# A change to a kernel

A Trainium2 kernel in Tile. Each change is traced through the code before it is run; then its result is given, and at the end why.

## The inputs

From the reference program:

~~~python
kernel_name = 'mk_adj_preln_d2_adj_512_cc55c8'
def setup_inputs(seed: int = 0):
    np.random.seed(seed)
    _w = jnp.asarray
    def _rec_inputs():
        import jax
        import jax.numpy as jnp
        _gk = jax.random.key(seed)
        x = -0.001547 + 1.001 * jax.random.normal(jax.random.fold_in(_gk, 1), (128, 128, 512), jnp.float32)
        _w = (1.0 + jnp.arange(128, dtype=jnp.float32)) ** -0.5
        _w = _w / _w.mean()
        _pij = jnp.clip(0.03125 * _w[:, None] * _w[None, :], 0.0, 1.0)
        _a = jax.random.uniform(jax.random.fold_in(_gk, 2), (128, 128)) < _pij
        _a = jnp.logical_or(_a, jnp.swapaxes(_a, -1, -2))
        _a = jnp.logical_or(_a, jnp.eye(128, dtype=bool))
        _af = _a.astype(jnp.float32)
        _af = _af * jax.random.uniform(jax.random.fold_in(_gk, 3), (128, 128), jnp.float32, 0.05, 0.237401)
        adj = _af
        return x, adj
    x, adj = _rec_inputs()
    def _L0_gnn_setup():
        import jax, jax.numpy as jnp
        import numpy as np
        key = jax.random.key(seed)
        k1, k2, k3, k4 = jax.random.split(key, 4)
        B, D, N = (4, 128, 512)
        scale = 1.0 / np.sqrt(2 * D)
        x = jax.random.normal(k1, (B, D, N), dtype=jnp.float32)
        W1 = jax.random.normal(k2, (D, D), dtype=jnp.float32) * scale
        W2 = jax.random.normal(k3, (D, D), dtype=jnp.float32) * scale
        b = jax.random.normal(k4, (D,), dtype=jnp.float32) * scale
        return {'x': x, 'W1': W1, 'W2': W2, 'b': b}
    _L0_gnn_all = _L0_gnn_setup()
    _L0_gnn_in = {k: v for k, v in _L0_gnn_all.items() if k in ('b', )}
    del _L0_gnn_all
    def _L1_gnn_setup():
        import jax, jax.numpy as jnp
        import numpy as np
        B, N, D = (4, 2048, 512)
        H, HD = (8, 64)
        key = jax.random.key(seed)
        ks = jax.random.split(key, 6)
        x = jax.random.normal(ks[0], (B, N, D), dtype=jnp.float32)
        adj = (jax.random.uniform(ks[1], (N, N)) < 0.1).astype(jnp.float32)
        adj = jnp.maximum(adj, jnp.eye(N, dtype=jnp.float32))
        s = 0.02
        Wq = jax.random.normal(ks[2], (D, H * HD), dtype=jnp.float32) * s
        Wk = jax.random.normal(ks[3], (D, H * HD), dtype=jnp.float32) * s
        Wv = jax.random.normal(ks[4], (D, H * HD), dtype=jnp.float32) * s
        bq = jnp.zeros((H * HD,), dtype=jnp.float32)
        bk = jnp.zeros((H * HD,), dtype=jnp.float32)
        bv = jnp.zeros((H * HD,), dtype=jnp.float32)
        return {'x': x, 'adj': adj, 'Wq': Wq, 'bq': bq, 'Wk': Wk, 'bk': bk, 'Wv': Wv, 'bv': bv}
    _L1_gnn_all = _L1_gnn_setup()
    _L1_gnn_in = {k: v for k, v in _L1_gnn_all.items() if k in ('Wq', 'bq', 'Wk', 'bk', 'Wv', 'bv', )}
    del _L1_gnn_all
    return {
        "x": x,
        "adj": adj,
        "L0_gnn_b": _L0_gnn_in["b"],
        "L1_gnn_Wq": _L1_gnn_in["Wq"],
        "L1_gnn_bq": _L1_gnn_in["bq"],
        "L1_gnn_Wk": _L1_gnn_in["Wk"],
        "L1_gnn_bk": _L1_gnn_in["bk"],
        "L1_gnn_Wv": _L1_gnn_in["Wv"],
        "L1_gnn_bv": _L1_gnn_in["bv"],
    }
~~~

## The kernel

This version passes the check below.

~~~python
from contextlib import ExitStack
import concourse.bass as bass
import concourse.tile as tile
from concourse import mybir
from concourse.masks import make_identity
from concourse._compat import with_exitstack
F32 = mybir.dt.float32
I32 = mybir.dt.int32
AF = mybir.ActivationFunctionType
ALU = mybir.AluOpType
AX = mybir.AxisListType
PSUM = bass.MemoryType.PSUM
P = 128
G = 4
H, HD = 8, 64
HE = HD + 1
NC = 4
Q = 32
NQ = P // Q
EPS = 1e-5
SUM_LO, SUM_HI = 1e-25, 1e25
def general(ctx, tc, x, b0_sb, bq_sb, bk_sb, bv_sb, w, W, adj_sb, adjT, ident, mhalf, out):
    nc = tc.nc
    for name in "qkv":
        nc.sync.dma_start(W[name], w[name].rearrange("(c p) f -> p c f", p=P))
    B, D, N = x.shape
    sb = ctx.enter_context(tc.tile_pool(name="gen", bufs=1))
    ps = ctx.enter_context(tc.tile_pool(name="gen_ps", bufs=1, space=PSUM))
    mask = sb.tile([P, D], F32, name="g_mask")
    nc.vector.tensor_scalar(mask, adj_sb, 0.0, -1e9, op0=ALU.is_equal, op1=ALU.mult)
    mask_h = mask.unsqueeze(1).to_broadcast([P, H, D])
    with tc.For_i(0, B) as b:
        xt = sb.tile([P, N], F32, name="g_x")
        nc.sync.dma_start(xt, x[bass.ds(b, 1)].rearrange("b p n -> p (b n)"))
        st = sb.tile([P, 6], F32, name="g_st")
        mv = sb.tile([P, 2], F32, name="g_mv")
        nc.vector.bn_stats(st, xt)
        nc.vector.bn_aggr(mv, st)
        ve = sb.tile([P, 1], F32, name="g_ve")
        nc.vector.tensor_scalar_add(ve, mv[:, 1:2], EPS)
        rstd = sb.tile([P, 1], F32, name="g_rstd")
        nc.gpsimd.tensor_tensor(rstd, ve, mhalf, op=ALU.pow)
        hn = sb.tile([P, N], F32, name="g_hn")
        nc.vector.tensor_scalar(hn, xt, mv[:, 0:1], 0.0, op0=ALU.subtract, op1=ALU.max)
        nc.scalar.activation(hn, hn, AF.Copy, scale=rstd)
        ph = ps.tile([P, NC, D], F32, name="g_ph")
        for c in range(NC):
            nc.tensor.transpose(ph[:, c, :], hn[:, c * P : (c + 1) * P], ident)
        hT = sb.tile([P, NC, D], F32, name="g_hT")
        nc.scalar.copy(hT, ph)
        pa = ps.tile([P, N], F32, name="g_pa")
        nc.tensor.matmul(pa, adjT, hn, start=True, stop=True)
        amax = sb.tile([P, 1], F32, name="g_amax")
        nc.vector.reduce_max(amax, pa, axis=AX.X)
        c_sb = sb.tile([P, 1], F32, name="g_c")
        nc.vector.tensor_scalar(c_sb, amax, b0_sb, 0.0, op0=ALU.add, op1=ALU.max)
        qkT = []
        for name, bias, scale in (("q", bq_sb, HD ** -0.5), ("k", bk_sb, 1.0)):
            t = sb.tile([P, NC, D], F32, name=f"g_{name}T")
            for f in range(NC):
                pp = ps.tile([P, D], F32, name="g_pp")
                for c in range(NC):
                    nc.tensor.matmul(
                        pp, W[name][:, c, f * P : (f + 1) * P], hT[:, c, :],
                        start=(c == 0), stop=(c == NC - 1),
                    )
                nc.vector.tensor_scalar(
                    t[:, f, :], pp, bias[:, f : f + 1], scale, op0=ALU.add, op1=ALU.mult
                )
            qkT.append(t)
        pv = ps.tile([P, N], F32, name="g_pa")
        for c in range(NC):
            nc.tensor.matmul(
                pv, hT[:, c, :], W["v"][:, c, :], start=(c == 0), stop=(c == NC - 1)
            )
        v = sb.tile([P, N], F32, name="g_v")
        nc.vector.tensor_add(v, pv, bv_sb)
        psc = ps.tile([P, 2, NC, D], F32, name="g_psc")
        for f in range(NC):
            for j in range(2):
                r = slice(j * HD, (j + 1) * HD)
                nc.tensor.matmul(
                    psc[:, j, f, :], qkT[0][r, f, :], qkT[1][r, f, :], start=True, stop=True
                )
        w = sb.tile([P, H, D], F32, name="g_w")
        nc.vector.tensor_tensor(
            w, psc.rearrange("p j f d -> p (j f) d"), mask_h, op=ALU.add
        )
        nmax = sb.tile([P, H], F32, name="g_nmax")
        nc.vector.tensor_reduce(nmax, w, axis=AX.X, op=ALU.max, negate=True)
        ssum = sb.tile([P, H], F32, name="g_ssum")
        for h in range(H):
            nc.scalar.activation(
                w[:, h, :], w[:, h, :], AF.Exp, bias=nmax[:, h : h + 1],
                accum_out=ssum[:, h : h + 1],
            )
        rs = sb.tile([P, 2, NC], F32, name="g_rs")
        nc.vector.reciprocal(rs.rearrange("p j f -> p (j f)"), ssum)
        wT = sb.tile([P, H, D], F32, name="g_wT")
        for half in range(2):
            pw = ps.tile([P, NC, D], F32, name="g_ph")
            for f in range(NC):
                nc.tensor.transpose(pw[:, f, :], w[:, half * NC + f, :], ident)
            nc.vector.tensor_copy(wT[:, half * NC : (half + 1) * NC, :], pw)
        pav = ps.tile([P, NC, 2, HD], F32, name="g_pav")
        for j in range(2):
            for f in range(NC):
                h = 2 * f + j
                nc.tensor.matmul(
                    pav[:, f, j, :], wT[:, j * NC + f, :], v[:, h * HD : (h + 1) * HD],
                    start=True, stop=True,
                )
        o = sb.tile([P, NC, 2, HD], F32, name="g_o")
        nc.vector.tensor_tensor(
            o, pav,
            rs.rearrange("p j f -> p f j").unsqueeze(3).to_broadcast([P, NC, 2, HD]),
            op=ALU.mult,
        )
        y = sb.tile([P, N], F32, name="g_y")
        nc.vector.scalar_tensor_tensor(
            y, xt, c_sb, o.rearrange("p f j d -> p (f j d)"), op0=ALU.add, op1=ALU.add
        )
        nc.sync.dma_start(out[bass.ds(b, 1)].rearrange("b p n -> p (b n)"), y)
@with_exitstack
def tile_adj_preln_d2(
    ctx: ExitStack,
    tc: tile.TileContext,
    x: bass.AP,
    adj: bass.AP,
    b0: bass.AP,
    wq: bass.AP,
    bq: bass.AP,
    wk: bass.AP,
    bk: bass.AP,
    wv: bass.AP,
    bv: bass.AP,
    out: bass.AP,
):
    nc = tc.nc
    B, D, N = x.shape
    NG = B // G
    T = G * D
    HT2 = T // 2
    const = ctx.enter_context(tc.tile_pool(name="const", bufs=1))
    adj_sb = const.tile([P, D], F32, name="adj_sb")
    W = {n: const.tile([P, NC, N], F32, name=f"w{n}_sb") for n in "qkv"}
    WS = {n: const.tile([P, 4, 2, N // 2], F32, name=f"s{n}_sb") for n in "qkv"}
    WB = {
        n: const.tile([P, 4 if n == "v" else 3, 4, P], F32, name=f"ss{n}_sb") for n in "qkv"
    }
    b0_sb = const.tile([P, 1], F32, name="b0_sb")
    bq_sb = const.tile([P, NC], F32, name="bq_sb")
    bk_sb = const.tile([P, NC], F32, name="bk_sb")
    bv_sb = const.tile([P, N], F32, name="bv_sb")
    ident = const.tile([P, P], F32, name="ident")
    mhalf = const.tile([P, 1], F32, name="mhalf")
    adjT = const.tile([P, D], F32, name="adjT")
    live = const.tile([P, D], F32, name="live")
    RS = const.tile([P, B, H], F32, name="RS")
    ones = const.tile([P, 1], F32, name="ones")
    flag = const.tile([1, 1], I32, name="flag")
    V = const.tile([P, G, H, HE], F32, name="v")
    U = const.tile([P, 3, 2, N // 2], F32, name="u")
    T7 = const.tile([P, 2, N // 2], F32, name="t7")
    def fast(ctx):
        xpool = ctx.enter_context(tc.tile_pool(name="xpool", bufs=7))
        proj = ctx.enter_context(tc.tile_pool(name="proj", bufs=2))
        one = ctx.enter_context(tc.tile_pool(name="one", bufs=1))
        work = ctx.enter_context(tc.tile_pool(name="work", bufs=4))
        stat = ctx.enter_context(tc.tile_pool(name="stat", bufs=6))
        ps = ctx.enter_context(tc.tile_pool(name="ps", bufs=1, space=PSUM))
        CNT, w_of, O = [], {}, {}
        X, HN, TB, HT, HB, H2, QT, KT, C, AMAX, WA, RSTD, NMR, PR = ({} for _ in range(14))
        def bank(k):
            return ps.tile([P, 512], F32, name=f"bk{k}")
        def x_of(b):
            return X[b // 2][:, b % 2, :]
        def load(p):
            X[p] = xpool.tile([P, 2, N], F32, name="xp")
            nc.sync.dma_start(X[p], x[2 * p : 2 * p + 2].rearrange("b p n -> p b n"))
        def load_w(eng, name, h):
            src = dict(q=wq, k=wk, v=wv)[name]
            eng.dma_start(
                W[name][:, 2 * h : 2 * h + 2, :],
                src[2 * h * P : (2 * h + 2) * P].rearrange("(c p) f -> p c f", p=P),
            )
        nc.vector.memset(mhalf, -0.5)
        nc.scalar.dma_start(adj_sb, adj)
        for p in range(2):
            X[p] = xpool.tile([P, 2, N], F32, name="xp")
        for i in range(G):
            nc.sync.dma_start(x_of(i), x[i])
        nc.scalar.activation(live[:, 0:1], mhalf, AF.Copy)
        for name in "qkv":
            for h in range(2):
                load_w(nc.sync, name, h)
        nc.gpsimd.dma_start(b0_sb, b0.rearrange("(p o) -> p o", o=1))
        nc.gpsimd.dma_start(bq_sb, bq.rearrange("(c p) -> p c", p=P), allow_slow_non_contiguous=True)
        nc.gpsimd.dma_start(bk_sb, bk.rearrange("(c p) -> p c", p=P), allow_slow_non_contiguous=True)
        nc.gpsimd.dma_start(bv_sb, bv.rearrange("(o f) -> o f", o=1).to_broadcast([P, N]))
        for p in range(2, 5):
            load(p)
        make_identity(nc, ident)
        nc.gpsimd.memset(ones, 1.0)
        nc.gpsimd.memset(V[:, :, :, HD:HE], 1.0)
        pt = bank(0)
        nc.tensor.transpose(pt[:, :D], adj_sb, ident)
        nc.scalar.copy(adjT, pt[:, :D])
        live_h = live.unsqueeze(1).to_broadcast([P, NC, D])
        def norm(m):
            g, i = divmod(m, G)
            if i == 0:
                HT[g] = proj.tile([P, G, NC, D], F32, name="hT")
                AMAX[g] = stat.tile([P, G], F32, name="amax")
                C[g] = stat.tile([P, G], F32, name="c")
            if m < G:
                if m == 0:
                    O[0] = one.tile([P, G, N], F32, name="o")
                HN[m] = O[0][:, m]
            else:
                HN[m] = work.tile([P, N], F32, name="hn", bufs=3)
            st = stat.tile([P, 6], F32, name="st")
            mv = stat.tile([P, 2], F32, name="mv")
            nc.vector.bn_stats(st, x_of(m))
            nc.vector.bn_aggr(mv, st)
            ve = stat.tile([P, 1], F32, name="ve")
            nc.vector.tensor_scalar_add(ve, mv[:, 1:2], EPS)
            rstd = RSTD[m] = stat.tile([P, 1], F32, name="rstd")
            nc.gpsimd.tensor_tensor(rstd, ve, mhalf, op=ALU.pow)
            nmr = NMR[m] = stat.tile([P, 1], F32, name="nmr")
            nc.gpsimd.tensor_scalar(nmr, mv[:, 0:1], rstd, -1.0, op0=ALU.mult, op1=ALU.mult)
        def norm_act(m):
            HN[m] = work.tile([P, N], F32, name="hn", bufs=3)
            neg = stat.tile([P, 1], F32, name="neg", bufs=2)
            sq = stat.tile([P, 1], F32, name="sq", bufs=2)
            nc.scalar.activation(HN[m], x_of(m), AF.Copy, scale=-1.0 / N, accum_out=neg)
            nc.scalar.activation(HN[m], x_of(m), AF.Square, bias=neg, accum_out=sq)
            ve = stat.tile([P, 1], F32, name="ve")
            nc.gpsimd.tensor_scalar(ve, sq, 1.0 / N, EPS, op0=ALU.mult, op1=ALU.add)
            rstd = RSTD[m] = stat.tile([P, 1], F32, name="rstd")
            nc.gpsimd.tensor_tensor(rstd, ve, mhalf, op=ALU.pow)
            nmr = NMR[m] = stat.tile([P, 1], F32, name="nmr")
            nc.gpsimd.tensor_tensor(nmr, neg, rstd, op=ALU.mult)
        def norm_end(m, bv=True):
            nc.scalar.activation(HN[m], x_of(m), AF.Relu, scale=RSTD[m], bias=NMR[m])
            if m >= G and bv:
                add_bv(m)
        def add_bv(m):
            x_m = x_of(m)
            nc.gpsimd.tensor_tensor(x_m, x_m, bv_sb, op=ALU.add)
        def blocks(m):
            g, i = divmod(m, G)
            if i % 2 == 0:
                TB[g] = proj.tile([P, NQ, 2, NC, Q], F32, name="tb")
            nc.vector.transpose(
                TB[g][:, :, i % 2], HN[m].rearrange("p (c q n) -> p q c n", c=NC, q=NQ)
            )
        def move(m):
            g, i = divmod(m, G)
            if i % 2 == 1:
                for a in range(NQ):
                    for q in range(NQ):
                        nc.sync.dma_start(
                            HT[g][q * Q : (q + 1) * Q, i - 1 : i + 1, :, a * Q : (a + 1) * Q],
                            TB[g][a * Q : (a + 1) * Q, q],
                        )
        def transposes(m):
            g, i = divmod(m, G)
            ph = bank(3 + i % 2).rearrange("p (c d) -> p c d", c=NC)
            for c in range(NC):
                nc.tensor.transpose(ph[:, c], HN[m][:, c * P : (c + 1) * P], ident)
            nc.scalar.copy(HT[g][:, i], ph)
        def adjacency(m):
            g, i = divmod(m, G)
            pa = bank(7 if g > 0 else 5 + i % 2)
            nc.tensor.matmul(pa, adjT, HN[m], start=True, stop=True)
            nc.vector.reduce_max(AMAX[g][:, i : i + 1], pa, axis=AX.X)
            if i == G - 1:
                nc.vector.tensor_scalar(C[g], AMAX[g], b0_sb, 0.0, op0=ALU.add, op1=ALU.max)
        def h_quarters(g):
            if g in HB:
                return
            t = HT[g]
            t1 = t[:, 2:4, 0:2]
            if g == 0:
                t1 = one.tile([P, 4, D], F32, name="h23").rearrange("p (t c) d -> p t c d", t=2)
            HB[g] = dict(
                t1=t1,
                b11=t[:, 0:2, 0:2], b12=t[:, 2:4, 0:2], b21=t[:, 0:2, 2:4], b22=t[:, 2:4, 2:4]
            )
        def h_sum(g, k):
            o, a, b = ("t3 b22 b12", "t1 b12 b11", "t2 b22 t1", "t4 b21 t2")[k].split()
            h_quarters(g)
            if o != "t1":
                HB[g][o] = one.tile([P, 2, 2, D], F32, name=f"hs{k}")
            nc.vector.tensor_sub(HB[g][o], HB[g][a], HB[g][b])
        def h_blocks(g, k):
            h_quarters(g)
            b = HB[g]["t4 b22 b21 t1 t3".split()[k]].rearrange("p t c d -> p c t d")
            t = one.tile([P, 4, D], F32, name=f"h2{k}")
            H2[g, k] = [t[:, e] for e in range(4)]
            for o, x, y in (
                (t[:, 0:2], b[:, :, 1], b[:, 0]),
                (t[:, 2], b[:, 1, 1], t[:, 0]),
                (t[:, 3], b[:, 1, 0], t[:, 2]),
            ):
                nc.gpsimd.tensor_tensor(o, x, y, op=ALU.subtract)
        def w_blocks(n, k):
            if k < 3:
                return [WB[n][:, k, e] for e in range(4)]
            if k == 3:
                a = WA[n]["a21"]
                return [a[:, e // 2, e % 2 * P : (e % 2 + 1) * P] for e in range(4)]
            if n == "v":
                return [WB[n][:, 3, e] for e in range(4)]
            return [WA[n][a][:, 0, P : 2 * P] for a in "a22 s4 a12 s1".split()]
        def weight_blocks(eng, n, ks=(3, 2, 0, 1, 4)):
            for k in ks:
                a = WA[n]["a22 s4 a12 s1 s3".split()[k]].rearrange("p c (o f) -> p o c f", o=2)
                s = w_blocks(n, k)
                for o, x, op, y in (
                    (s[0], a[:, 1, 0], ALU.add, a[:, 1, 1]),
                    (s[2], s[0], ALU.subtract, a[:, 0, 0]),
                    (s[1], a[:, 0, 0], ALU.subtract, a[:, 1, 0]),
                    (s[3], a[:, 0, 1], ALU.subtract, s[2]),
                ):
                    eng.tensor_tensor(o, x, y, op=op)
        def weight_sum(eng, n, k):
            if k == 0:
                w = W[n]
                WA[n] = dict(
                    a11=w[:, 0:2, 0:HT2], a21=w[:, 0:2, HT2:N],
                    a12=w[:, 2:4, 0:HT2], a22=w[:, 2:4, HT2:N],
                    **{f"s{j + 1}": WS[n][:, j] for j in range(4)},
                )
            o, a, op, b = ("s1 a21 + a22", "s2 s1 - a11", "s3 a11 - a21", "s4 a12 - s2")[k].split()
            eng.tensor_tensor(
                WA[n][o], WA[n][a], WA[n][b], op=ALU.add if op == "+" else ALU.subtract
            )
        def weight_sums(eng, n):
            for k in range(4):
                weight_sum(eng, n, k)
        class Products:
            def __init__(self, g, n):
                self.g, self.n = g, n
                self.run, self.five = {}, {}
                self.k0 = 3 if n == "q" else 0
                if n == "q":
                    QT[g] = one.tile([P, NC, T], F32, name="qT")
                elif n == "k":
                    KT[g] = one.tile([P, NC, T], F32, name="kT")
                o_t = "(o d) -> p {} o t d" if n == "v" else "(t d) -> p {} o t d"
                r = "t" if n == "v" else "o"
                self.bk = lambda x: x.rearrange(f"p {r} " + o_t.format(""), d=D)
            def dst(self, f, t):
                if self.n == "v":
                    return V[:, 2 * t : 2 * t + 2, 4 * f : 4 * f + 4, 0:HD]
                o = (QT if self.n == "q" else KT)[self.g]
                return o[:, 2 * f : 2 * f + 2, t * HT2 : (t + 1) * HT2]
            def view(self, ap):
                return ap.rearrange("p r (h d) -> p r h d", d=HD) if self.n == "v" else ap
            def mm(self, bank, a, b, first=False, parts=range(4)):
                a, b = WA[self.n][a], HB[self.g][b]
                for i in parts:
                    r, c = divmod(i, 2)
                    if self.n == "v":
                        lhs, rhs = b[:, r, c], a[:, c]
                    else:
                        lhs, rhs = a[:, c, r * P : (r + 1) * P], b[:, :, c]
                    nc.tensor.matmul(
                        bank[:, r, :], lhs, rhs, start=first and i == 0, stop=i == 3,
                        skip_group_check=True,
                    )
            def bank(self, k):
                return bank(self.k0 + k).rearrange("p (r n) -> p r n", r=2)
            def biased(self, out, bank, f):
                if self.n == "v":
                    nc.scalar.copy(out, self.view(bank))
                    return
                bias = bq_sb if self.n == "q" else bk_sb
                for r in range(2):
                    nc.scalar.activation(
                        out[:, r], bank[:, r], AF.Identity,
                        bias=bias[:, 2 * f + r : 2 * f + r + 1],
                    )
            def more(self, to, what):
                nc.vector.tensor_tensor(to, to, what, op=ALU.add)
            def p1(self):
                self.a = self.bank(0)
                self.mm(self.a, "a11", "b11", True)
                self.u = U
                nc.scalar.copy(self.u[:, 0], self.a)
                if self.n == "v":
                    nc.scalar.copy(self.u[:, 1], self.a)
                else:
                    self.biased(self.u[:, 1], self.a, 1)
            def add_pf(self, out, bank, f):
                if self.n == "v":
                    nc.vector.tensor_tensor(out, bank, self.u[:, 0], op=ALU.add)
                    return
                bias = bq_sb if self.n == "q" else bk_sb
                for r in range(2):
                    nc.vector.scalar_tensor_tensor(
                        out[:, r], bank[:, r], bias[:, 2 * f + r : 2 * f + r + 1],
                        self.u[:, 0, r], op0=ALU.add, op1=ALU.add,
                    )
            def add(self, out, bank, more):
                nc.vector.tensor_tensor(out, self.view(bank), self.view(more), op=ALU.add)
            def p6a(self, parts=range(4)):
                if 0 in parts:
                    self.b = self.bank(1)
                self.mm(self.b, "s2", "t2", True, parts)
            def end6(self):
                self.add_pf(self.u[:, 2], self.b, 0)
            def p6(self):
                self.p6a()
                self.end6()
            def p2(self):
                self.mm(self.a, "a12", "b21")
                self.end2()
            def end2(self):
                self.biased(self.dst(0, 0), self.a, 0)
            def p7(self):
                self.mm(self.b, "s3", "t3")
                self.end7()
            def end7(self):
                self.add_pf(self.u[:, 0], self.b, 1)
            def p5(self):
                self.c = self.bank(2)
                self.mm(self.c, "s1", "t1", True)
                self.end5()
            def end5(self):
                self.add(self.dst(1, 1), self.c, self.u[:, 0])
            def p4(self):
                self.mm(self.b, "a22", "t4")
                self.end4()
            def end4(self):
                self.add(self.dst(1, 0), self.b, self.u[:, 1])
            def p3(self):
                self.mm(self.c, "s4", "b22")
                self.end3()
            def end3(self):
                self.add(self.dst(0, 1), self.c, self.u[:, 2])
            def parts_of(self, k):
                i = {4: 0, 3: 1, 2: 2, 5: 3, 7: 4}[k]
                a = WA[self.n]["a22 s4 a12 s1 s3".split()[i]].rearrange("p c (o f) -> p o c f", o=2)
                b = HB[self.g]["t4 b22 b21 t1 t3".split()[i]].rearrange("p t c d -> p c t d")
                return a, b, w_blocks(self.n, i), H2[self.g, i]
            def block_mm(self, out, w, h, start=False):
                lhs, rhs = (h, w) if self.n == "v" else (w, h)
                nc.tensor.matmul(out, lhs, rhs, start=start, stop=True, skip_group_check=True)
            def inner(self, k):
                x = self.bk({5: self.c, 3: self.c, 7: self.b, 4: self.b, 2: self.a}[k])
                a, b, s, t = self.parts_of(k)
                self.block_mm(x[:, 0, 0], a[:, 0, 1], b[:, 1, 0])
                self.block_mm(x[:, 0, 1], s[3], b[:, 1, 1])
                self.block_mm(x[:, 1, 0], a[:, 1, 1], t[3])
            def sums(self, k):
                if k == 5:
                    self.c = self.bank(2)
                    return self.scr[:, 1, 0], self.bk(self.c)[:, 1, 1]
                if k in (3, 4):
                    return self.scr[:, 0, 4 - k], self.scr[:, 1, 4 - k]
                i = {2: (2, 5), 7: (0, 3)}[k][self.n != "q"]
                x = bank(i)
                return x[:, 0:D], x[:, D : 2 * D]
            def first(self, k, start=False):
                if k == 5:
                    self.scr = bank(6).rearrange("p (m k d) -> p m k d", m=2, k=2)
                a, b, s, t = self.parts_of(k)
                self.run[k], self.five[k] = self.sums(k)
                self.block_mm(self.run[k], a[:, 0, 0], b[:, 0, 0], start)
                self.block_mm(self.five[k], s[0], t[0], k == 5)
            def sixth(self, k):
                a, b, s, t = self.parts_of(k)
                self.block_mm(self.run[k], s[2], t[2])
            def seventh(self, k):
                a, b, s, t = self.parts_of(k)
                self.block_mm(self.run[k], s[1], t[1])
            def more(self, to, what):
                while len(what.shape) < len(to.shape):
                    what = what.unsqueeze(1)
                nc.vector.tensor_tensor(to, to, what.to_broadcast(to.shape), op=ALU.add)
            def to(self, k, o, t):
                o_t = "(o d) -> p {} o t d" if self.n == "v" else "(t d) -> p {} o t d"
                r = "t" if self.n == "v" else "o"
                if k == 2:
                    d = self.dst(0, 0)
                    if self.n == "v":
                        return d.rearrange("p t (o h) d -> p o t h d", o=2)[:, o, t]
                    return d.rearrange("p o (t d) -> p o t d", t=2)[:, o, t]
                if k == 5:
                    return self.bk(self.u[:, 0])[:, o, t]
                if k == 7:
                    return self.t[:, o, t]
                u = self.u[:, 1:3]
                return u.rearrange(f"p k {r} " + o_t.format("k"), d=D)[:, :, o, t]
            def add_blocks(self, k, o, t, m):
                if k == 4:
                    what = self.scr[:, 1 if m == 5 else 0]
                    for i in range(2):
                        for j in range(2):
                            if (o == i or o == slice(0, 2)) and (t == j or t == slice(0, 2)):
                                to = self.to(4, i, j)
                                nc.vector.tensor_tensor(to, to, what, op=ALU.add)
                    return
                what = self.five[k] if m == 5 else self.run[k]
                if self.n == "v" and k == 2:
                    what = what.rearrange("p (h d) -> p h d", d=HD)
                self.more(self.to(k, o, t), what)
            def first_to(self, k):
                if k == 7:
                    self.t = self.bk(T7)
                    nc.scalar.copy(self.t[:, 0, 0], self.run[7])
                    nc.scalar.copy(self.t[:, :, 1], self.five[7].unsqueeze(1).to_broadcast([P, 2, D]))
                    return
                self.add_blocks(k, 0, 0, 1)
                if k == 5:
                    self.add_blocks(k, 0, 1, 5)
                else:
                    self.add_blocks(k, slice(0, 2), 1, 5)
            def sixth_to(self, k):
                self.add_blocks(k, 0, 1, 6)
            def terms7(self, i):
                u = self.u[:, i]
                nc.gpsimd.tensor_tensor(u, u, T7, op=ALU.add)
            def seventh_to(self, k):
                if k == 7:
                    nc.scalar.copy(self.t[:, 1, 0], self.run[7])
                    self.add_blocks(7, 1, 1, 7)
                    return
                self.add_blocks(k, 1, slice(0, 2), 7)
        def steps(p, tail):
            t = tail + [lambda: None] * 8
            return [
                [t[0], p.p1],
                [call(p.first, 5, True), call(p.first_to, 5), t[1], call(p.p6a, (0,)), call(p.first, 7, True), call(p.first_to, 7), call(p.p6a, (1,)), call(p.sixth, 5),
                 call(p.sixth_to, 5), call(p.p6a, (2,)), call(p.seventh, 5), call(p.seventh_to, 5),
                 call(p.sixth, 7), call(p.sixth_to, 7), call(p.p6a, (3,)), p.end6],
                [call(p.first, 2, True), call(p.seventh, 7), call(p.seventh_to, 7), call(p.terms7, 0), call(p.inner, 2), p.end2,
                 call(p.first, 4, True), call(p.first, 3), call(p.first_to, 2), call(p.first_to, 4), call(p.terms7, 1)],
                [call(p.inner, 7), p.end7, call(p.inner, 5)],
                [call(p.sixth, 2), call(p.sixth_to, 2), call(p.sixth, 4), call(p.sixth, 3), call(p.sixth_to, 4), p.end5],
                [call(p.inner, 4), call(p.seventh, 2), call(p.seventh_to, 2), call(p.inner, 3),
                 call(p.seventh, 4), call(p.seventh, 3), call(p.seventh_to, 4)],
            ]
        def later(p):
            return [p.end4, p.end3]
        def call(m, *a):
            return lambda: m(*a)
        def plain_q(t, f):
            if t == 0 and f == 0:
                QT[0] = one.tile([P, NC, T], F32, name="qT")
            h = HT[0][:, 2 * t : 2 * t + 2]
            pq = bank(2 * t + f).rearrange("p (r n) -> p r n", r=2)
            for r in range(2):
                for c in range(NC):
                    nc.tensor.matmul(
                        pq[:, r, :], W["q"][:, c, (2 * f + r) * P : (2 * f + r + 1) * P],
                        h[:, :, c], start=r == 0 and c == 0, stop=r == 1 and c == NC - 1,
                        skip_group_check=True,
                    )
            for r in range(2):
                k = 2 * f + r
                nc.scalar.activation(
                    QT[0][:, k, t * HT2 : (t + 1) * HT2], pq[:, r], AF.Identity,
                    bias=bq_sb[:, k : k + 1],
                )
        def spare_tile():
            t = proj.tile([P, NQ, 2, NC, Q], F32, name="tb")
            return t.rearrange("p a i c r -> p (a i c r)")
        def scores(g):
            for i in range(G):
                psc = [bank(2 * i + j).rearrange("p (f d) -> p f d", f=NC) for j in range(2)]
                for f in range(NC):
                    for j in range(2):
                        r = slice(j * HD, (j + 1) * HD)
                        nc.tensor.matmul(
                            psc[j][:, f, :],
                            KT[g][r, f, i * D : (i + 1) * D],
                            QT[g][r, f, i * D : (i + 1) * D],
                            start=True, stop=True,
                        )
                w = w_of[g * G + i] = work.tile([P, 2, NC, D], F32, name="w")
                for j in range(2):
                    nc.scalar.activation(w[:, j], psc[j], AF.Exp, scale=HD ** -0.5)
        def mask(eng, b, j):
            w = w_of[b]
            eng.tensor_tensor(w[:, j], w[:, j], live_h, op=ALU.mult)
        def apply(g, n_last=G):
            o = O[g] = one.tile([P, G, N], F32, name="o")
            parts = []
            for i in range(G):
                b = g * G + i
                w = w_of.pop(b)
                if i % n_last == 0:
                    last = bank(7 if i == 0 else 0)
                main = bank(3 + i)
                for h in range(H):
                    pav, c = (main, h * HE) if h < H - 1 else (last, i % n_last * HE)
                    for k in range(2):
                        r = slice(k * HD, (k + 1) * HD)
                        nc.tensor.matmul(
                            pav[r, c : c + HE], w[:, h % 2, h // 2, r], V[:, i, h, :],
                            start=True, stop=True,
                        )
                parts.append((
                    main[:, 0 : 7 * HE].rearrange("p (h e) -> p h e", e=HE),
                    RS[:, b, 0:7],
                    o[:, i, 0 : 7 * HD].rearrange("p (h d) -> p h d", d=HD),
                ))
                if i % n_last == n_last - 1:
                    i0 = i + 1 - n_last
                    parts.append((
                        last[:, 0 : n_last * HE].rearrange("p (i e) -> p i e", e=HE),
                        RS[:, b + 1 - n_last : b + 1, 7],
                        o[:, i0 : i + 1, 7 * HD : N],
                    ))
            for po, rs, oo in parts:
                nc.vector.reciprocal(rs, po[:, :, HD])
                nc.vector.tensor_tensor(
                    oo, po[:, :, 0:HD],
                    rs.unsqueeze(2).to_broadcast([P, rs.shape[1], HD]), op=ALU.mult,
                )
        def add_c(b):
            x_b = x_of(b)
            nc.scalar.activation(x_b, x_b, AF.Identity, bias=C[b // G][:, b % G : b % G + 1])
        def residual(b, eng=nc.vector):
            y = O[b // G][:, b % G]
            eng.tensor_tensor(y, x_of(b), y, op=ALU.add)
            nc.sync.dma_start(out[b], y)
        def count(b0, b1):
            r = RS[:, b0:b1].rearrange("p b h -> p (b h)")
            ok = (spare_tile() if b0 == 0 else live)[:, 0 : (b1 - b0) * H]
            cnt = const.tile([P, 1], F32, name=f"cnt{len(CNT)}")
            CNT.append(cnt)
            nc.vector.tensor_single_scalar(ok, r, SUM_LO, op=ALU.is_ge)
            nc.vector.scalar_tensor_tensor(
                ok, r, SUM_HI, ok, op0=ALU.is_le, op1=ALU.mult, accum_out=cnt
            )
        def next_norms(m):
            return {
                1: [(norm_end, m, False)], 3: [(norm_end, m + 1, False)],
                4: [(adjacency, m)],
                6: [(blocks, m)], 7: [(norm_act, m + 2)], 8: [(norm_end, m + 2, False)],
                9: [(adjacency, m + 1)], 10: [(blocks, m + 1), (move, m + 1)], 11: [(add_bv, m)], 13: [(norm_act, m + 3)],
                14: [(norm_end, m + 3, False), (add_bv, m + 1)], 15: [(add_bv, m + 2), (add_bv, m + 3)],
                16: [(adjacency, m + 2)],
            }
        with tc.manual_schedule():
            for m in range(G):
                norm(m)
                if m < 2:
                    norm_end(m)
            transposes(0)
            transposes(1)
            norm_end(2)
            norm_end(3)
            nc.vector.tensor_single_scalar(live, adjT, 0.0, op=ALU.not_equal)
            adjacency(0)
            adjacency(1)
            transposes(2)
            transposes(3)
            weight_sums(nc.gpsimd, "v")
            plain_q(0, 0)
            weight_sums(nc.vector, "k")
            for k in range(4):
                h_sum(0, k)
            adjacency(2)
            norm(G)
            norm_end(G)
            plain_q(0, 1)
            norm(G + 1)
            norm_end(G + 1)
            adjacency(3)
            plain_q(1, 0)
            blocks(G)
            blocks(G + 1)
            move(G + 1)
            plain_q(1, 1)
            k = Products(0, "k")
            more = {
                0: [(adjacency, G), (norm, G + 2), (norm_end, G + 2)],
                1: [(norm, G + 3), (norm_end, G + 3), (blocks, G + 2)],
                2: [(adjacency, G + 1)], 3: [(blocks, G + 3), (move, G + 3)],
                4: [(adjacency, G + 2)], 5: [(adjacency, G + 3)],
            }
            for s, p in enumerate((k.p1, k.p6, k.p2, k.p7, k.p5, k.p4, k.p3)):
                p()
                for f, m in more.get(s, ()):
                    f(m)
            weight_sums(nc.gpsimd, "q")
            weight_blocks(nc.gpsimd, "q")
            for g in range(NG):
                b = g * G
                if g > 0:
                    apply(g - 1)
                scores(g)
                part, tail = [], []
                for p in [Products(g, "v")] + [Products(g + 1, n) for n in "qk" if g + 1 < NG]:
                    if p.n == "v" and g in (0, NG - 1):
                        part += [
                            [p.p1], [p.p6], [p.p2], [p.p7], [p.p5], [p.p4, p.p3],
                        ]
                        continue
                    part += steps(p, tail)
                    tail = later(p)
                    if p.n == "k":
                        part[-1] += tail
                        tail = []
                todo = {s: [] for s in range(len(part))}
                def add(s, *what):
                    todo[s].append(what)
                m = b + 2 * G
                if g + 1 < NG:
                    if g > 0:
                        blocks(m - 2)
                        blocks(m - 1)
                        move(m - 1)
                        for i in range(G):
                            residual(b - G + i, nc.gpsimd)
                    if m < B:
                        norm(m)
                        norm(m + 1)
                    else:
                        count(0, b)
                    if 0 < g < NG - 1:
                        add(0, adjacency, m - 1)
                    for k, s in enumerate((3, 4, 4, 5)):
                        add(s, h_sum, g + 1, k)
                    for k, s in ((3, 4), (4, 4), (2, 5), (1, 5), (0, 5)):
                        add(s, h_blocks, g + 1, k)
                    if g + 2 < NG:
                        for s, l in next_norms(m).items():
                            for what in l:
                                add(s, *what)
                    for k, s in enumerate((8, 8, 9, 9, 10, 10, 14, 14)):
                        add(s, mask, nc.gpsimd, b + k // 2, k % 2)
                    if g + 2 < NG:
                        add(0, load, 2 * g + 5)
                    if g + 3 < NG:
                        add(8, load, 2 * g + 6)
                else:
                    for k, s in enumerate((0, 0, 0, 0, 2, 2, 3, 4)):
                        add(s, mask, nc.vector, b + k // 2, k % 2)
                    for i, s in enumerate((0, 0, 0, 1)):
                        add(s, residual, b - G + i)
                for i in range(G):
                    add((2, 5, 9, 15)[i] if g + 1 < NG else i + 1, add_c, b + i)
                if g == 0:
                    for s, k in enumerate((3, 2, 0, 1, 4)):
                        add(s, weight_blocks, nc.vector, "k", (k,))
                    add(4, weight_blocks, nc.gpsimd, "v", (3, 2))
                    add(15, weight_blocks, nc.gpsimd, "v", (0, 1, 4))
                    for i in range(G):
                        add(15, add_bv, i)
                for s, ps_ in enumerate(part):
                    for p in ps_:
                        p()
                    for f, *args in todo[s]:
                        f(*args)
            g = NG - 1
            apply(g, 2)
            count(B - 2 * G, B)
            for i in range(G):
                residual(g * G + i, nc.gpsimd if i < 2 else nc.vector)
            pc = bank(1)
            for k in range(2):
                nc.tensor.matmul(pc[0:1, 0:1], CNT[k], ones, start=k == 0, stop=k == 1)
            nc.scalar.copy(flag, pc[0:1, 0:1])
    with ExitStack() as c:
        fast(c)
    n_ok = nc.values_load(flag[0:1, 0:1])
    with tc.If(n_ok != B * D * H):
        with ExitStack() as c:
            w = dict(q=wq, k=wk, v=wv)
            general(c, tc, x, b0_sb, bq_sb, bk_sb, bv_sb, w, W, adj_sb, adjT, ident, mhalf, out)
_INS = [
    "x", "adj", "L0_gnn_b", "L1_gnn_Wq", "L1_gnn_bq", "L1_gnn_Wk", "L1_gnn_bk",
    "L1_gnn_Wv", "L1_gnn_bv",
]
_OUTS = [((128, 128, 512), "float32")]
def kernel(**inputs):
    import numpy as _np
    import concourse.bacc as _bacc
    import concourse.tile as _tile
    from concourse import mybir as _mybir
    from concourse.bass_utils import run_bass_kernel_spmd as _run
    nc = _bacc.Bacc("TRN2", target_bir_lowering=False, num_devices=1)
    arrays, args = {}, []
    for name in _INS:
        a = _np.ascontiguousarray(inputs[name])
        arrays[f"in_{name}_dram"] = a
        args.append(nc.dram_tensor(f"in_{name}_dram", a.shape, _mybir.dt.from_np(a.dtype), kind="ExternalInput").ap())
    for i, (shape, dtype) in enumerate(_OUTS):
        dt = _mybir.dt.from_np(_np.dtype(dtype))
        args.append(nc.dram_tensor(f"out_{i}_dram", shape, dt, kind="ExternalOutput").ap())
    with _tile.TileContext(nc) as tc:
        tile_adj_preln_d2(tc, *args)
    r = _run(nc, [arrays], core_ids=[0])
    got = tuple(r.results[0][f"out_{i}_dram"] for i in range(len(_OUTS)))
    return got[0]
~~~

## The check

Each version is built for the chip and then run in the instruction-level simulator with its race detector on. The run must end, and the outputs must be finite and agree with the reference within bounds. A version can fail by a data race, a semaphore race, a deadlock, NaN or inf, wrong values, a read of memory that it has not written, or a refusal by the build. The simulator fills memory that was never written with NaN and refuses most reads of bytes that still belong to an earlier tile. Tile gives a tile its slot at its first write; tiles of one tag take their slots in the order in which the code first writes them, while other ready work may be reordered; a deadlock over slots is found when the kernel is built. The race detector takes semaphore waits and drains, with what follows from them, as order. Queue order serves between TensorE's matmuls and transposes, except in the row-tile case below; on another engine it does not order a compute instruction's write after an earlier compute instruction's read, whatever the distance. It also counts as data races, when nothing orders them, two engines on one PSUM bank and 32-partition quadrant, reads included; two matmuls from different row tiles of one tiling mode into one bank and quadrant; and two Pool instructions in which different Q7 cores both read or both write the same 16 partitions, the cores being counted from each operand's start partition. A wait on an engine's compute instruction covers its earlier compute instructions. Most reads of SBUF or PSUM bytes last written under another tensor's name are refused, padding included.

## Change 1, to the kernel above

~~~diff
--- before.py
+++ after.py
@@ -270,13 +270,18 @@
             for c in range(NC):
                 nc.tensor.transpose(ph[:, c], HN[m][:, c * P : (c + 1) * P], ident)
             nc.scalar.copy(HT[g][:, i], ph)
-        def adjacency(m):
+        PA = {}
+        def product(m):
+            PA[m] = bank(7 if m >= G else 5 + m % 2)
+            nc.tensor.matmul(PA[m], adjT, HN[m], start=True, stop=True)
+        def maximum(m):
             g, i = divmod(m, G)
-            pa = bank(7 if g > 0 else 5 + i % 2)
-            nc.tensor.matmul(pa, adjT, HN[m], start=True, stop=True)
-            nc.vector.reduce_max(AMAX[g][:, i : i + 1], pa, axis=AX.X)
+            nc.vector.reduce_max(AMAX[g][:, i : i + 1], PA[m], axis=AX.X)
             if i == G - 1:
                 nc.vector.tensor_scalar(C[g], AMAX[g], b0_sb, 0.0, op0=ALU.add, op1=ALU.max)
+        def adjacency(m):
+            product(m)
+            maximum(m)
         def h_quarters(g):
             if g in HB:
                 return
@@ -294,16 +299,19 @@
             if o != "t1":
                 HB[g][o] = one.tile([P, 2, 2, D], F32, name=f"hs{k}")
             nc.vector.tensor_sub(HB[g][o], HB[g][a], HB[g][b])
-        def h_blocks(g, k):
+        def h_blocks(g, k, parts=range(3)):
             h_quarters(g)
             b = HB[g]["t4 b22 b21 t1 t3".split()[k]].rearrange("p t c d -> p c t d")
-            t = one.tile([P, 4, D], F32, name=f"h2{k}")
-            H2[g, k] = [t[:, e] for e in range(4)]
-            for o, x, y in (
+            if 0 in parts:
+                H2[g, k] = one.tile([P, 4, D], F32, name=f"h2{k}")
+            t = H2[g, k]
+            sums = (
                 (t[:, 0:2], b[:, :, 1], b[:, 0]),
                 (t[:, 2], b[:, 1, 1], t[:, 0]),
                 (t[:, 3], b[:, 1, 0], t[:, 2]),
-            ):
+            )
+            for i in parts:
+                o, x, y = sums[i]
                 nc.gpsimd.tensor_tensor(o, x, y, op=ALU.subtract)
         def w_blocks(n, k):
             if k < 3:
@@ -454,7 +462,7 @@
                 a, b, s, t = self.parts_of(k)
                 self.block_mm(x[:, 0, 0], a[:, 0, 1], b[:, 1, 0])
                 self.block_mm(x[:, 0, 1], s[3], b[:, 1, 1])
-                self.block_mm(x[:, 1, 0], a[:, 1, 1], t[3])
+                self.block_mm(x[:, 1, 0], a[:, 1, 1], t[:, 3])
             def sums(self, k):
                 if k == 5:
                     self.c = self.bank(2)
@@ -464,19 +472,27 @@
                 i = {2: (2, 5), 7: (0, 3)}[k][self.n != "q"]
                 x = bank(i)
                 return x[:, 0:D], x[:, D : 2 * D]
-            def first(self, k, start=False):
+            def first(self, k, start=False, m=None):
                 if k == 5:
                     self.scr = bank(6).rearrange("p (m k d) -> p m k d", m=2, k=2)
                 a, b, s, t = self.parts_of(k)
                 self.run[k], self.five[k] = self.sums(k)
-                self.block_mm(self.run[k], a[:, 0, 0], b[:, 0, 0], start)
-                self.block_mm(self.five[k], s[0], t[0], k == 5)
+                if k == 5:
+                    self.block_mm(self.five[k], s[0], t[:, 0], True)
+                if m != 1:
+                    self.block_mm(self.run[k], a[:, 0, 0], b[:, 0, 0], start)
+                if m != 0 and k != 5:
+                    self.block_mm(self.five[k], s[0], t[:, 0])
+            def first43(self):
+                for m in range(2):
+                    for k in (4, 3):
+                        self.first(k, k == 4 and m == 0, m)
             def sixth(self, k):
                 a, b, s, t = self.parts_of(k)
-                self.block_mm(self.run[k], s[2], t[2])
+                self.block_mm(self.run[k], s[2], t[:, 2])
             def seventh(self, k):
                 a, b, s, t = self.parts_of(k)
-                self.block_mm(self.run[k], s[1], t[1])
+                self.block_mm(self.run[k], s[1], t[:, 1])
             def more(self, to, what):
                 while len(what.shape) < len(to.shape):
                     what = what.unsqueeze(1)
@@ -530,22 +546,24 @@
                     self.add_blocks(7, 1, 1, 7)
                     return
                 self.add_blocks(k, 1, slice(0, 2), 7)
-        def steps(p, tail):
+        def steps(p, tail, mid):
             t = tail + [lambda: None] * 8
             return [
                 [t[0], p.p1],
-                [call(p.first, 5, True), call(p.first_to, 5), t[1], call(p.p6a, (0,)), call(p.first, 7, True), call(p.first_to, 7), call(p.p6a, (1,)), call(p.sixth, 5),
-                 call(p.sixth_to, 5), call(p.p6a, (2,)), call(p.seventh, 5), call(p.seventh_to, 5),
-                 call(p.sixth, 7), call(p.sixth_to, 7), call(p.p6a, (3,)), p.end6],
-                [call(p.first, 2, True), call(p.seventh, 7), call(p.seventh_to, 7), call(p.terms7, 0), call(p.inner, 2), p.end2,
-                 call(p.first, 4, True), call(p.first, 3), call(p.first_to, 2), call(p.first_to, 4), call(p.terms7, 1)],
-                [call(p.inner, 7), p.end7, call(p.inner, 5)],
-                [call(p.sixth, 2), call(p.sixth_to, 2), call(p.sixth, 4), call(p.sixth, 3), call(p.sixth_to, 4), p.end5],
-                [call(p.inner, 4), call(p.seventh, 2), call(p.seventh_to, 2), call(p.inner, 3),
-                 call(p.seventh, 4), call(p.seventh, 3), call(p.seventh_to, 4)],
+                [call(p.first, 5, True), call(p.first_to, 5), t[1], call(p.p6a, (0,)),
+                 call(p.first, 7, True), call(p.first_to, 7), call(p.p6a, (1, 2)),
+                 call(p.sixth, 5), call(p.sixth_to, 5), call(p.sixth, 7), call(p.sixth_to, 7),
+                 call(p.p6a, (3,)), call(p.seventh, 5), call(p.seventh_to, 5), p.end6],
+                [call(p.first, 2, True), call(p.seventh, 7), call(p.seventh_to, 7), call(p.terms7, 0), mid,
+                 call(p.inner, 2), p.end2, call(p.inner, 5), call(p.first43), call(p.first_to, 2),
+                 call(p.first_to, 4), call(p.terms7, 1)],
+                [call(p.inner, 7), p.end7, p.end5],
+                [call(p.sixth, 2), call(p.sixth_to, 2), call(p.sixth, 4), call(p.sixth, 3), call(p.sixth_to, 4)],
+                [call(p.inner, 4), call(p.inner, 3), call(p.seventh, 2), call(p.seventh, 4),
+                 call(p.seventh, 3), call(p.seventh_to, 2), call(p.seventh_to, 4), p.end4],
             ]
         def later(p):
-            return [p.end4, p.end3]
+            return [lambda: None, p.end3]
         def call(m, *a):
             return lambda: m(*a)
         def plain_q(t, f):
@@ -640,12 +658,13 @@
             )
         def next_norms(m):
             return {
-                1: [(norm_end, m, False)], 3: [(norm_end, m + 1, False)],
-                4: [(adjacency, m)],
-                6: [(blocks, m)], 7: [(norm_act, m + 2)], 8: [(norm_end, m + 2, False)],
-                9: [(adjacency, m + 1)], 10: [(blocks, m + 1), (move, m + 1)], 11: [(add_bv, m)], 13: [(norm_act, m + 3)],
-                14: [(norm_end, m + 3, False), (add_bv, m + 1)], 15: [(add_bv, m + 2), (add_bv, m + 3)],
-                16: [(adjacency, m + 2)],
+                1: [(norm_end, m, False)], 4: [(norm_end, m + 1, False)],
+                3: [(product, m)], 5: [(maximum, m)],
+                8: [(norm_act, m + 2)],
+                9: [(product, m + 1)], 10: [(blocks, m), (norm_end, m + 2, False), (norm_act, m + 3)], 11: [(blocks, m + 1), (move, m + 1), (maximum, m + 1)],
+                13: [(norm_end, m + 3, False), (blocks, m + 2)], 14: [],
+                15: [(product, m + 2)] + [(add_bv, m + i) for i in range(4)],
+                16: [(maximum, m + 2), (blocks, m + 3), (move, m + 3)],
             }
         with tc.manual_schedule():
             for m in range(G):
@@ -703,7 +722,12 @@
                             [p.p1], [p.p6], [p.p2], [p.p7], [p.p5], [p.p4, p.p3],
                         ]
                         continue
-                    part += steps(p, tail)
+                    mid = lambda: None
+                    if p.n == "q":
+                        mid = lambda: [
+                            h_blocks(g + 1, k, (i,)) for k, i in ((0, 1), (1, 1), (0, 2), (1, 2))
+                        ]
+                    part += steps(p, tail, mid)
                     tail = later(p)
                     if p.n == "k":
                         part[-1] += tail
@@ -714,9 +738,6 @@
                 m = b + 2 * G
                 if g + 1 < NG:
                     if g > 0:
-                        blocks(m - 2)
-                        blocks(m - 1)
-                        move(m - 1)
                         for i in range(G):
                             residual(b - G + i, nc.gpsimd)
                     if m < B:
@@ -728,13 +749,16 @@
                         add(0, adjacency, m - 1)
                     for k, s in enumerate((3, 4, 4, 5)):
                         add(s, h_sum, g + 1, k)
-                    for k, s in ((3, 4), (4, 4), (2, 5), (1, 5), (0, 5)):
-                        add(s, h_blocks, g + 1, k)
+                    for s, k, *i in (
+                        (4, 3, 0), (4, 4, 0), (4, 3, 1), (4, 4, 1), (5, 2, 0), (5, 2, 1), (5, 2, 2),
+                        (5, 0, 0), (5, 1, 0), (5, 3, 2), (5, 4, 2),
+                    ):
+                        add(s, h_blocks, g + 1, k, i)
                     if g + 2 < NG:
                         for s, l in next_norms(m).items():
                             for what in l:
                                 add(s, *what)
-                    for k, s in enumerate((8, 8, 9, 9, 10, 10, 14, 14)):
+                    for k, s in enumerate((8, 8, 9, 9, 10, 14, 14, 14)):
                         add(s, mask, nc.gpsimd, b + k // 2, k % 2)
                     if g + 2 < NG:
                         add(0, load, 2 * g + 5)
~~~

### Trace

1. Hunks in order.
 - `adjacency` splits into `product` (PSUM tag bk7 for m >= 4, else bk5/bk6) and `maximum`; the new dict `PA` holds the bank.
 - `h_blocks` takes `parts`; `H2[g, k]` is now the tile itself, not a list of slices (tags h20..h24, bufs 1).
 - `inner`, `first`, `sixth`, `seventh` index `t[:, e]`. `first` takes `m` and, for k = 5, issues the `five` matmul first. `first43` is new.
 - `steps` takes `mid`; inner 5, end5 and end4 move earlier; `later` keeps only end3.
 - `next_norms` has a new timetable (tags hn, tb, hT, bk7).
 - The loop builds `mid` for q, drops the leading `blocks`/`move`, spreads `h_blocks`, and shifts two mask entries.

2. Does bk7 stay untouched between `product` and `maximum`? They sit at steps 3/5, 9/11 and 15/16. Inside the parts, `bank` is called with k0+0..2 (0-2 or 3-5), with 6 for `scr`, and in `sums` with 2, 5, 0, 3. Bank 7 is used by `apply` and `scores`, both before the parts. The fourth maximum is `add(0, adjacency, m - 1)` in the next group, also after `scores`. At g = NG-2 this still runs (`0 < g < NG - 1`), so C[NG-1] is written. For g = 0, `adjacency(7)` ran in the prologue. No overlap.

3. hn has three slots, so m+3 takes the slot of m. First writes are norm_end(m) at step 1, norm_end(m+1) at 4, norm_act(m+2) at 8, norm_act(m+3) at 10. Is HN[m] finished by then? product(m) is at step 3, and in step 10's list `(blocks, m)` stands before `(norm_act, m + 3)`. Yes. In the next group, HN of the new m replaces the old m+1, last read at 11. The new m+1 (step 4) replaces the old m+2, read at 13 and 15. The new m+2 (step 8) replaces the old m+3, read at 16 and at the new step 0. Every release precedes the new first write in code order, so no slot cycle forms.

4. Is each HN written before it is read? product(m) 3 after norm_end 1; product(m+1) 9 after 4; product(m+2) 15 after 10; adjacency(m+3) next step 0 after 13. blocks at 10, 11, 13, 16 follow norm_ends at 1, 4, 10, 13. `add_bv` at step 15 changes x in place after all four norm_ends have read it (last at 13). The neg/sq pair has two buffers and is used at 8 and 10 only.

5. tb has two slots: blocks(m) opens one at 10, blocks(m+1) fills it at 11, move(m+1) reads it at 11. blocks(m+2) opens the next at 13, and blocks(m+3) and move(m+3) finish at 16. `TB[g]` is rebound only after the first move. The removed leading blocks/move for m-2 and m-1 therefore already ran one group earlier; for g = 1 as well, since g = 0 now runs them at 13 and 16. The last group's come at g = NG-3. `count(0, b)` at NG-2 takes a spare tb after that.

6. HT[g+2] is first written by move(m+1) at step 11 into HT[g]'s slot. The last reads of HT[g] are v's matmuls at step 5 (`inner 3`); end3 in step 7 reads PSUM and U only. h_sum(g+2) reads HT[g+2] in the next group at step 3, after move(m+3).

7. H2 has one buffer per k. h_blocks indices 0..4 belong to products 4, 3, 2, 5, 7. New tiles for 3 and 4 open after step 4; v's last use of product 5 is inner 5 in step 2, and of product 7 inner 7 in step 3. Tiles 2, 0, 1 open after step 5, where products 2, 4, 3 end. The source sums: t3 at step 3, t1 at 4, t4 at 5, and `h_sum` entries are appended before `h_blocks`, so they run first.

8. Are the late slices written before q reads them? For products 5 and 7: part 0 and 1 at step 4, part 2 at 5, used from step 7. For product 2: all at 5. For 4 and 3: part 0 at step 5; parts 1 and 2 in `mid` at step 8, in order (0,1), (1,1), (0,2), (1,2), so t[:, 2] precedes t[:, 3]. `first43` follows in the same list and needs t[:, 0]; sixth at step 10 needs t[:, 2]; inner at 11 needs t[:, 3]. `g` in the lambda is read in the same iteration. The starred `i` is a list such as [0], legal for `0 in parts`. Tile slices as operands are ordinary views. Each new Pool operand is SBUF and spans all 128 partitions.

9. Accumulation bits. The Trainium skill's PSUM page says that a starting matmul clears the bits of the whole bank over its quadrants, after which others overwrite where clear and add where set. `first(5)`: five starts bank c, run starts bank 6; different banks, so the swapped order is harmless. inner 5 then writes the three other blocks of c with clear bits. `first43` issues run4 (start), run3, five4, five3: only one start on bank 6, and it comes before the rest. five4 covers run5's columns; run5's last reader `seventh_to 5` is in step 1. The four hold single terms afterwards, as wanted.

10. p6a with parts (1, 2) runs i = 1 then i = 2 with no start; start was at i = 0, stop at 3. run5 and run7: sixth, sixth_to, then seventh, so each reader sees the intended partial sum. The Vector read between two TensorE writes is a dependency that Tile tracks.

11. Values of U. end6 forms u2 = b + u0 after first_to, sixth_to, seventh_to of 5: still last in its list. terms7(0) comes after end6. end7 updates u0, then end5 reads c + u0; c then holds product 5 alone, since inner 3 is at step 5. inner 5 before inner 7 touches another bank. Does end4 still see all of product 4 and T7? u1 gets first_to 4 and terms7(1) in step 2, sixth_to in 4, seventh_to in 5, and b gets inner 4 before end4. Yes.

12. Does the next product clobber U early? p1 overwrites u0 and u1; end5 and end4 have now read them. u2 waits for end3 at `t[1]`, and the next end6 is later. The no-op in `later` keeps end3 at index 1. For k both are appended to its last list.

13. Bank reuse between products: q's c is bk5, v's `sums(2)` bank, last read by seventh_to 2 in v's step 5. q's sums(2) takes bk2 in its third list, after v's end3. q's sums(7) takes bk0 after v's end2. k's b takes bk1 after v's end4; k's sums(7) takes bk3 after q's end2. All readers come first, so no slot cycle and no stale read.

14. Masks now end at step 14, before the next `apply`; w tiles stay live until then. Is `live` still intact? `count` uses it as scratch only at the end.

15. Ranking: no fault found. The riskiest new access is norm_act(m+3) taking HN[m]'s slot at step 10, closed by `10: [(blocks, m), (norm_end, m + 2, False), (norm_act, m + 3)]`; next is end5 ahead of product 3, closed by `inner 3` standing in the last list. The remaining risk is a wait or bank pair that the printed lines do not show. The forecast is that it passes.

Verdict before the run: it passes the check (chance of passing: 88 in 100).

### Result

The version passed the check.

## Why change 1 passed

A near version read memory that it had not written, or went out of bounds:

~~~text
RuntimeError: Attempt to read data for sbuf tensor h22_623 (id: 121) accessed memory that's uninitialized
~~~

From that version to this one:

~~~diff
--- before.py
+++ after.py
@@ -478,8 +478,10 @@
                 a, b, s, t = self.parts_of(k)
                 self.run[k], self.five[k] = self.sums(k)
+                if k == 5:
+                    self.block_mm(self.five[k], s[0], t[:, 0], True)
                 if m != 1:
                     self.block_mm(self.run[k], a[:, 0, 0], b[:, 0, 0], start)
-                if m != 0:
-                    self.block_mm(self.five[k], s[0], t[:, 0], k == 5)
+                if m != 0 and k != 5:
+                    self.block_mm(self.five[k], s[0], t[:, 0])
             def first43(self):
                 for m in range(2):
@@ -662,5 +664,5 @@
                 9: [(product, m + 1)], 10: [(blocks, m), (norm_end, m + 2, False), (norm_act, m + 3)], 11: [(blocks, m + 1), (move, m + 1), (maximum, m + 1)],
                 13: [(norm_end, m + 3, False), (blocks, m + 2)], 14: [],
-                15: [(add_bv, m + i) for i in range(4)] + [(product, m + 2)],
+                15: [(product, m + 2)] + [(add_bv, m + i) for i in range(4)],
                 16: [(maximum, m + 2), (blocks, m + 3), (move, m + 3)],
             }
@@ -724,5 +726,5 @@
                     if p.n == "q":
                         mid = lambda: [
-                            h_blocks(g + 1, k, (i,)) for k, i in ((2, 1), (1, 1), (0, 2), (1, 2))
+                            h_blocks(g + 1, k, (i,)) for k, i in ((0, 1), (1, 1), (0, 2), (1, 2))
                         ]
                     part += steps(p, tail, mid)
@@ -749,6 +751,6 @@
                         add(s, h_sum, g + 1, k)
                     for s, k, *i in (
-                        (4, 3, 0), (4, 4, 0), (4, 3, 1), (4, 4, 1), (5, 2, 0), (5, 0, 0), (5, 1, 0),
-                        (5, 2, 2), (5, 3, 2), (5, 4, 2), (5, 0, 1),
+                        (4, 3, 0), (4, 4, 0), (4, 3, 1), (4, 4, 1), (5, 2, 0), (5, 2, 1), (5, 2, 2),
+                        (5, 0, 0), (5, 1, 0), (5, 3, 2), (5, 4, 2),
                     ):
                         add(s, h_blocks, g + 1, k, i)
~~~

The place where this change could most easily break is the splitting of `h_blocks`. Its third sum, `(t[:, 3], b[:, 1, 0], t[:, 2])`, reads the slice that the second sum writes, so part 1 must run before part 2 for each `k`. The passing version keeps that order for all five tiles. For `k = 2` the line `(5, 2, 0), (5, 2, 1), (5, 2, 2),` does it within one step. For 3 and 4, part 1 stands at step 4 and part 2 at step 5. For 0 and 1, `mid` runs `((0, 1), (1, 1), (0, 2), (1, 2))`.

The near version listed `(5, 2, 2)` at step 5 but left `(2, 1)` to `mid`, which runs at step 8 in q's third list. Part 2 of `k = 2` therefore read `t[:, 2]` of the tile tagged `h22` before any instruction had written it. The message names `h22_623` and uninitialized memory, which fits the first trip, `g = 0`. The rule, that the bytes of `h22` read here must have been written, comes from the message; the order comes from the code. The reordered `first` and the moved `product` do not touch that slice.

On a chip. No chip run of this version is shown, and a pass in the simulator leaves that open.

The trace in hindsight. The forecast was right. Step 8 decided it: it asks who writes each late slice before q reads it. For `k = 2` it says only "all at 5" and does not set part 1 before part 2 there, which is the order the near version broke; the list does keep it. One false count: step 1 says the loop "shifts two mask entries", but only the sixth entry changes, from 10 to 14. Step 15 ranked the `hn` slot as riskiest; the near run points to `h_blocks` instead. The result settles the step 15 doubt about an unseen wait or bank pair, for the simulator only.

To carry over. When a chain of dependent sums is split into parts that are queued at different steps, list each part's reads and check, for every tile, that the part writing a slice is issued before the part reading it.
